# A change to a kernel

A Trainium2 kernel in raw Bass. Each change is traced through the code before it is run; then its result is given, and at the end why.

## The inputs

From the reference program:

~~~python
kernel_name = 'mk_recurrent_d2_jaxref_r8_5fe01c'
~~~

The reference program's inputs, by name, type and shape:

~~~text
L0_attn_x: float32 [32, 256, 128]
L0_attn_time_decay: float32 [128, 1]
L0_attn_time_first: float32 [128, 1]
L0_attn_time_mix: float32 [1, 1, 128]
L0_attn_Wk: float32 [128, 128]
L0_attn_Wv: float32 [128, 128]
L0_attn_Wr: float32 [128, 128]
L0_attn_Wo: float32 [128, 128]
L0_ffn_k0: bool [256, 512]
L0_ffn_k1: bool [512, 512]
L0_ffn_k2: bool [512, 128]
L0_ffn_s0: float32 []
L0_ffn_s1: float32 []
L0_ffn_s2: float32 []
L1_attn_W_in: float32 [128, 512]
L1_attn_conv_w: float32 [256, 1, 4]
L1_attn_conv_b: float32 [256]
L1_attn_W_x: float32 [256, 288]
L1_attn_W_dt: float32 [16, 256]
L1_attn_b_dt: float32 [256]
L1_attn_W_out: float32 [256, 128]
L1_ffn_shared_up: float32 [2, 64, 128]
L1_ffn_shared_down: float32 [2, 128, 64]
L1_ffn_routed_up: float32 [16, 64, 128]
L1_ffn_routed_down: float32 [16, 128, 64]
L1_ffn_router_w: float32 [16, 128]
~~~

## The kernel

This version passes the check below. Parts that the changes do not touch are left out, as marked.

~~~python
from contextlib import ExitStack
import math
import concourse.bass as bass
from concourse import mybir
ALU = mybir.AluOpType
ACT = mybir.ActivationFunctionType
AX = mybir.AxisListType
F32 = mybir.dt.float32
F16 = mybir.dt.float16
BF16 = mybir.dt.bfloat16
U8 = mybir.dt.uint8
P = 128
EPS = 1e-5
ARENA = 25 * 1024
WK_EPS = 1e-9
K_CAP = 60.0
SP_CAP = 30.0
XS = 2.0 ** 11
W0S = 2.0 ** -4
W1S = 2.0 ** -9
FS = 4.0 * 2.0 ** 2
ZS = 2.0 ** -21
SEM_NAMES = """
# ... lines 24 to 33 left out
def build(nc, A, out):
    B, T, C = A["L0_attn_x"].shape
    SEQ = 512 // T
    N = SEQ * T
    J = N // P
    G = B * T // N
    F = A["L0_ffn_k0"].shape[1]
    FC = F // P
    POOLED = 2
    DI = A["L1_attn_W_in"].shape[1] // 2
    IC = DI // P
    DS = A["L1_attn_W_dt"].shape[0]
    TAPS = A["L1_attn_conv_w"].shape[2]
    NR, E, _ = A["L1_ffn_routed_up"].shape
    NS = A["L1_ffn_shared_up"].shape[0]
    TOP_K = 4
    UC = (NS + NR) * E // P
    RC = NR * E // P
    assert G % 2 == 0
    GP = 3
    GV = RC - GP
    I_IN, I_UP, I_RW, I_WX, I_DT, I_CW, I_CB = range(7)
    NSC = 7
    XC_S, C_FAC, B_FAC, D_FAC = range(4)
    x_d = A["L0_attn_x"].rearrange("b t c -> (b t) c").rearrange("(g p j) c -> g p (j c)", p=P, j=J)
    out_d = out.rearrange("b t c -> (b t) c").rearrange("(g p j) c -> g p (j c)", p=P, j=J)
    with ExitStack() as ctx:
        def sb(name, shape, dt=F32):
            return ctx.enter_context(nc.sbuf_tensor(name, shape, dt))
        sem = {n: ctx.enter_context(nc.semaphore(n)) for n in SEM_NAMES}
        bank = [ctx.enter_context(nc.psum_tensor(f"bank{i}", [P, 512], F32)) for i in range(8)]
# ... lines 65 to 97 left out
        upH = sb("upH", [P, UC * P], F16)
        upL = sb("upL", [P, UC * P], F16)
        rwH = sb("rwH", [P, NR], F16)
        rwL = sb("rwL", [P, NR], F16)
        w_inH = sb("w_inH", [P, 2 * DI], F16)
        w_inL = sb("w_inL", [P, 2 * DI], F16)
# ... lines 104 to 107 left out
        xinv = sb("xinv", [P, 3])
# ... lines 109 to 123 left out
        xn = sb("xn", [P, J, P])
        xh = sb("xh", [P, N], F16)
        xl = sb("xl", [P, N], F16)
        thf = sb("thf", [P, N])
        gp = sb("gp", [P, N])
        sg = sb("sg", [P, N])
        prev = sb("prev", [P, SEQ, T])
# ... lines 131 to 135 left out
        def tile(layer, shape, dt=F32):
            size = math.prod(shape[1:]) * (2 if dt in (F16, BF16) else 4) // 4
            flat = arena[0:shape[0], used[layer]:used[layer] + size]
            used[layer] += size
            flat = flat if dt == F32 else flat.bitcast(dt)
            names = "abcd"[:len(shape) - 1]
            if len(names) == 1:
                return flat
            return flat.rearrange(f"p ({' '.join(names)}) -> p {' '.join(names)}", **dict(zip(names, shape[1:])))
# ... lines 145 to 180 left out
        cr = tile(1, [P, IC, N])
        bx = tile(1, [P, IC, N])
        H = tile(1, [P, IC, N])
        yb = tile(1, [P, IC, N])
# ... lines 185 to 211 left out
        WQ_ALL, WA_ALL, WK_ALL, WB_ALL = (16 * len(w) for w in (loads_q, loads_a, loads_k, loads_b))
# ... lines 213 to 218 left out
        UB, NB = len(up_b), len(up_b) + len(dn_b)
        assert len(up_b[-1]) == 2 and len(dn_b[-1]) == 1
        b_T, b_K, b_V, b_RX, b_Z0, b_Z1, b_S, b_F = bank
        q_T, q_Q, _, _, _, _, q_S, q_F = bank
        q_D = (bank[2], bank[3])
        q_U = (bank[4], bank[5])
        b_Z = ((b_K, b_V, b_Z0, b_Z1), (b_Z0, b_Z1, b_Z0, b_Z1))
        block = ctx.enter_context(nc.Block())
        def after(eng, semaphore, value):
            if not (isinstance(value, int) and value <= 0):
                eng.wait_ge(semaphore, value)
        def has(n):
            return not isinstance(n, int) or 0 <= n < G
        def at_most(n):
            return min(n, G) if isinstance(n, int) else n
        def bodies(eng, body, between={}):
            def peeled(n):
                body(n)
                if n in between:
                    between[n]()
            for n in range(3):
                peeled(n)
            with eng.Fori(3, G - 1) as n:
                body(n)
            for n in range(G - 1, G + 2):
                peeled(n)
        def paired(eng, body):
            for n in range(3):
                body(n, n % 2)
            with eng.Fori(0, (G - 4) // 2) as i:
                body(2 * i + 3, 1)
                body(2 * i + 4, 0)
            for n in range(G - 1, G + 2):
                body(n, n % 2)
        TAP_ORDER = ((0, 0), (0, 1), (1, 0), (0, 2), (1, 1), (1, 2))
        CONV_AT = {kt: i + 1 for i, kt in enumerate(TAP_ORDER)}
        CONV_DONE = [CONV_AT[k, TAPS - 2] for k in range(IC)]
        def xs_of(n):
            return x_all[:, bass.ds(n * N, N)]
        def seqs(ap):
            return ap.rearrange("p (s t) -> p s t", s=SEQ)
        @block.sync
        def _(sp):
            sp.dma_start(xs_of(0), x_d[0]).then_inc(sem["x_loaded"], 16)
            for dst, src in loads_q:
                sp.dma_start(dst, src).then_inc(sem["wq_loaded"], 16)
            sp.wait_ge(sem["x_loaded"], 16)
            sp.dma_start(xs_of(1), x_d[1]).then_inc(sem["x_loaded"], 16)
            sp.wait_ge(sem["rank_clear"], 2)
            for dst, src in loads_b:
                sp.dma_start(dst, src, allow_slow_non_contiguous=dst.shape[1] == IC).then_inc(sem["wb_loaded"], 16)
            with sp.Fori(2, G) as n:
                sp.wait_ge(sem["x_loaded"], n * 16)
                sp.dma_start(xs_of(n), x_d[bass.ds(n, 1)].rearrange("g p f -> (g p) f")).then_inc(sem["x_loaded"], 16)
            def store(n):
                sp.wait_ge(sem["b_out"], n + 1)
                dst = out_d[n] if isinstance(n, int) else out_d[bass.ds(n, 1)].rearrange("g p f -> (g p) f")
                sp.dma_start(dst, xs_of(n)).then_inc(sem["stored"], 16)
            for n in range(3):
                store(n)
            with sp.Fori(3, G) as n:
                store(n)
            sp.wait_ge(sem["stored"], 16 * G)
        @block.gpsimd
        def _(pool):
# ... lines 284 to 308 left out
            def normalise(n, ph):
                for step in range(3):
                    normalise_step(n, ph, step)
# ... lines 312 to 347 left out
            def spread_of_rows(n):
                pool.wait_ge(sem["b_stat"], n + 1)
                g.tensor_tensor(ve[:, :], mv[:, :, 1], epsc[:, :], ALU.add).then_inc(sem["b_vareps"], 1)
                pool.wait_ge(sem["b_vareps"], n + 1)
                g.tensor_tensor(rstd[:, :], ve[:, :], neghalf[:, :], ALU.pow).then_inc(sem["b_rstd"], 1)
            def constants():
                pool.wait_ge(sem["absmax_ready"], NSC)
                g.partition_all_reduce(amax[:, :], amax[:, :], P, bass.bass_isa.ReduceOp.max).then_inc(sem["absmax_all"], 1)
            bodies(pool, layer0, {1: constants, G - 1: lambda: spread_of_rows(0)})
            def spread_gates(n):
                wide = [P, J, NR, P // NR]
                pool.wait_ge(sem["b_gt"], n + 1)
                pool.wait_ge(sem["b_rs"], n + 1)
                after(pool, sem["b_gtT"], n)
                g.tensor_tensor(gx[:, :, :, :], gt[:, :, :].unsqueeze(3).to_broadcast(wide),
                                rs[:, :].unsqueeze(2).unsqueeze(3).to_broadcast(wide), ALU.mult).then_inc(sem["b_gx"], 1)
            def layer1(n):
                f, m = n, n - 1
                if has(m):
                    for c in range(GV, RC):
                        pool.wait_ge(sem["b_act"], UC * m + c + 2)
                        after(pool, sem["b_down"], UC * m)
                        pool.wait_ge(sem["b_gate"], m + 1)
                        g.tensor_tensor(prod[:, c, :], act[:, c + 1, :], gate[:, :], ALU.mult).then_inc(sem["b_actp"], 1)
                if has(f) and has(f + 1):
                    spread_of_rows(f + 1)
                if has(f):
                    spread_gates(f)
                if has(m):
                    for k in range(IC):
                        pool.wait_ge(sem["b_cr"], IC * m + k + 1)
                        pool.wait_ge(sem["b_scan"], IC * m + k + 1)
                        after(pool, sem["b_s"], m)
                        g.tensor_tensor(yb[:, k, :], H[:, k, :], cr[:, k, :], ALU.mult).then_inc(sem["b_y"], 1)
            bodies(pool, layer1)
        @block.scalar
        def _(actv):
# ... lines 385 to 390 left out
            actv.wait_ge(sem["chan_ready"], 1)
            a.activation(tch[:, 1:2], tch[:, 0:1], ACT.Exp, scale=-1.0).then_inc(sem["chan_ready"], 1)
            a.activation(tch[:, 2:3], chan[:, 1:2], ACT.Exp).then_inc(sem["chan_ready"], 1)
            actv.wait_ge(sem["mix_ready"], 1)
            def high(layer, n, j):
                actv.wait_ge(sem[("a_z0", "a_z1")[layer]], FC * n + j + 1)
                if layer:
                    after(actv, sem["a_f"], n)
                src = b_Z[layer][j][:, :]
                if layer and j < POOLED:
                    after(actv, sem["a_low"], POOLED * n)
                    a.activation(relu[:, j, :], src, ACT.Relu).then_inc(sem["a_relu"], 1)
                    actv.wait_ge(sem["a_relu"], POOLED * n + j + 1)
                    src = relu[:, j, :]
                a.activation(hh[:, layer, j, :], src, ACT.Relu).then_inc(sem[("a_hi0", "a_hi1")[layer]], 1)
            def layer0(n):
                f, m = n, n - 1
                if has(f):
                    actv.wait_ge(sem["a_xnT"], f + 1)
                    after(actv, sem["a_xm"], f)
                    a.activation(prev[:, :, 1:T], seqs(b_T[:, :])[:, :, 0:T - 1], ACT.Copy,
                                 scale=tch[:, 3:4]).then_inc(sem["a_prev"], 1)
                    after(actv, sem["a_z0"], FC * f)
                    a.activation(xh[:, :], b_T[:, :], ACT.Copy, scale=XS).then_inc(sem["a_xh"], 1)
# ... lines 415 to 429 left out
                if has(f):
                    actv.wait_ge(sem["a_kv"], f + 1)
                    after(actv, sem["a_wkv"], f)
                    a.activation(kvc[:, :], kv[:, :], ACT.Copy, scale=tch[:, 2:3]).then_inc(sem["a_kvc"], 1)
                    actv.wait_ge(sem["a_r"], f + 1)
                    a.activation(thr[:, :], b_RX[:, :], ACT.Tanh, scale=0.5).then_inc(sem["a_thr"], 1)
                    high(0, f, 0)
                    actv.wait_ge(sem["a_thr"], f + 1)
                    after(actv, sem["a_ysr"], f)
                    a.activation(sr[:, :], thr[:, :], ACT.Copy, scale=0.5, bias=0.5).then_inc(sem["a_sr"], 1)
                    high(0, f, 1)
                    high(0, f, 2)
                    high(0, f, 3)
                if has(m):
                    actv.wait_ge(sem["a_f"], m + 1)
                    after(actv, sem["a_gp"], m)
                    if isinstance(m, int) and m == 0:
                        actv.wait_ge(sem["const_done"], 1)
                    a.activation(thf[:, :], b_F[:, :], ACT.Tanh, scale=c3[:, 2:3]).then_inc(sem["a_thf"], 1)
            def weights():
                turned_high(0)
                actv.wait_ge(sem["scales_ready"], 1)
                for i in range(UB):
                    actv.wait_ge(sem["prep_turned"], i + 1)
                    w = min(UC * P - 4 * i * P, 4 * P)
                    last = a.activation(upH[:, 4 * i * P:4 * i * P + w], (b_K, b_V)[i % 2][:, 0:w], ACT.Copy,
                                        scale=wsc[:, I_UP:I_UP + 1])
                    if i == UB - 1:
                        last = a.activation(rwH[:, :], (b_K, b_V)[i % 2][:, w:w + NR], ACT.Copy, scale=wsc[:, I_RW:I_RW + 1])
                    last.then_inc(sem["prep_high"], 1)
            def turned_high(n):
                actv.wait_ge(sem["b_xnT"], n + 1)
                after(actv, sem["b_up"], UC * n)
                a.activation(xh[:, :], q_T[:, :], ACT.Copy, scale=XS).then_inc(sem["b_xh"], 1)
            bodies(actv, layer0, {G: weights})
            GELU_SET, EXP_SET, SILU_SET = "gelu_and_others", "natural_log_exp_and_others", "silu_and_others"
            def layer1(n, par):
                f, m, t = n, n - 1, n - 2
                def gates_out():
                    actv.wait_ge(sem["b_gtT"], m + 1)
                    after(actv, sem["b_actg"], GV * m)
                    after(actv, sem["b_actp"], GP * m)
                    a.activation(gate[:, :], q_Q[:, :], ACT.Copy).then_inc(sem["b_gate"], 1)
                def ffn_silu():
                    actv.wait_ge(sem["b_down"], UC * (t + 1))
                    after(actv, sem["b_sg"], t)
                    a.activation(gp[:, :], q_F[:, :], ACT.Silu).then_inc(sem["b_g"], 1)
                def conv_input(k):
                    actv.wait_ge(sem["b_xin"], IC * f + k + 1)
                    after(actv, sem["b_conv"], IC * f * (TAPS - 1))
                    after(actv, sem["b_xc"], IC * f)
                    a.activation(u[:, k, :], q_U[k][:, :], ACT.Identity, scale=cws[:, k, TAPS - 1:TAPS],
                                 bias=cb[:, k:k + 1]).then_inc(sem["b_u0"], 1)
                def res_silu(k):
                    actv.wait_ge(sem["b_res"], IC * f + k + 1)
                    if has(t):
                        actv.wait_ge(sem["b_cr"], IC * t + k + 1)
                    a.activation(r[:, par, k, :], (q_T, q_S)[k][:, :], ACT.Silu,
                                 scale=xinv[:, I_IN:I_IN + 1]).then_inc(sem["b_r"], 1)
                def high_z():
                    actv.wait_ge(sem["b_z"], m + 1)
                    after(actv, sem["b_b"], m)
                    a.activation(z[:, :], q_D[0][:, :], ACT.Copy, scale=ZS).then_inc(sem["b_zh"], 1)
                def step_size(k):
                    actv.wait_ge(sem["b_d"], IC * m + k + 1)
                    after(actv, sem["b_delta"], IC * m)
                    a.activation(xdt[:, k, :], q_D[1 - k][:, :], ACT.Identity, scale=fac[:, D_FAC:D_FAC + 1],
                                 bias=bdt[:, k:k + 1]).then_inc(sem["b_xdt"], 1)
                def conv_silu(k):
                    actv.wait_ge(sem["b_conv"], IC * f * (TAPS - 1) + CONV_DONE[k])
                    if has(t):
                        actv.wait_ge(sem["b_bx"], IC * t + IC)
                    a.activation(xc[:, par, k, :], u[:, k, :], ACT.Silu).then_inc(sem["b_xc"], 1)
                def exponential(k):
                    actv.wait_ge(sem["b_xdt"], IC * m + k + 1)
                    a.activation(e_[:, k, :], xdt[:, k, :], ACT.Exp).then_inc(sem["b_e"], 1)
                def logarithm(k):
                    actv.wait_ge(sem["b_em"], IC * m + k + 1)
                    a.activation(e_[:, k, :], e_[:, k, :], ACT.Ln, bias=1.0).then_inc(sem["b_ln"], 1)
                def high_xc(k):
                    actv.wait_ge(sem["b_xc"], IC * f + k + 1)
                    after(actv, sem["b_c"], IC * f)
                    a.activation(xch[:, k, :], xc[:, par, k, :], ACT.Copy, scale=fac[:, XC_S:XC_S + 1]).then_inc(sem["b_xch"], 1)
                def gelu(c):
                    actv.wait_ge(sem["b_up"], UC * f + c + 1)
                    if has(m):
                        if c > GV:
                            actv.wait_ge(sem["b_actp"], GP * m + c - GV)
                        elif c:
                            actv.wait_ge(sem["b_actg"], GV * m + c)
                        else:
                            actv.wait_ge(sem["b_down"], UC * m + 1)
                    a.activation(act[:, c, :], q_U[c % 2][:, :], ACT.Gelu, scale=xinv[:, I_UP:I_UP + 1]).then_inc(sem["b_act"], 1)
                if has(m):
                    gates_out()
                if has(t):
                    ffn_silu()
                if has(f):
                    conv_input(0)
                    conv_input(1)
                if has(m):
                    high_z()
                    step_size(0)
                if has(f):
                    res_silu(0)
# ... lines 535 to 544 left out
                if has(f):
                    actv.wait_ge(sem["b_lg"], f + 1)
                    after(actv, sem["b_gt"], f)
                    a.activation(pe_[:, :, 0:NR], lg[:, :, :], ACT.Exp, scale=xinv[:, I_RW:I_RW + 1]).then_inc(sem["b_pe"], 1)
                    high_xc(0)
                if has(m):
# ... lines 551 to 556 left out
                    high_xc(1)
                    for c in range(2, UC):
                        gelu(c)
                if has(f) and has(f + 1):
                    turned_high(f + 1)
                a.preload_act_table_set(SILU_SET)
            a.preload_act_table_set(SILU_SET)
            paired(actv, layer1)
        @block.vector
        def _(dve):
            v = nc.vector
            steps = [0]
            def link(ins):
                steps[0] += 1
                ins.then_inc(sem["chain"], 1)
                dve.wait_ge(sem["chain"], steps[0])
            def row_stats(n):
                for j in range(J):
                    last = v.bn_stats(st[:, j, :], x_all[:, bass.ds(n * N + j * P, P)])
                last.then_inc(sem["bn_done"], 1)
            def row_moments(ready):
                for j in range(J):
                    last = v.bn_aggr(mv[:, j, :], st[:, j, :])
                last.then_inc(ready, 1)
# ... lines 581 to 584 left out
            def links(*instructions):
                for ins in instructions:
                    steps[0] += 1
                    ins.then_inc(sem["chain"], 1)
                dve.wait_ge(sem["chain"], steps[0])
            dve.wait_ge(sem["wa_loaded"], WA_ALL)
            v.tensor_scalar(tch[:, 3:4], chan[:, 2:3], -1.0, 1.0, ALU.mult, ALU.add).then_inc(sem["mix_ready"], 1)
# ... lines 592 to 608 left out
            def low(layer, n, j):
                dve.wait_ge(sem[("a_hi0", "a_hi1")[layer]], FC * n + j + 1)
                v.scalar_tensor_tensor(hl[:, layer, j, :], b_Z[layer][j][:, :], 0.0, hh[:, layer, j, :],
                                       ALU.max, ALU.subtract).then_inc(sem[("a_lo0", "a_lo1")[layer]], 1)
# ... lines 613 to 674 left out
            def magnitudes():
                flat = "p a b -> p (a b)"
                dve.wait_ge(sem["wb_loaded"], WB_ALL)
                dve.wait_ge(sem["const_ready"], 9)
                for i, w in ((I_IN, w_in[:, :]), (I_UP, up_n[:, :, :].rearrange(flat)), (I_RW, rw_n[:, :]),
                             (I_WX, wx[:, :, :].rearrange(flat)), (I_DT, wdt[:, :]),
                             (I_CW, cw[:, :, :].rearrange(flat)), (I_CB, cb[:, :])):
                    v.tensor_reduce(amax[0:w.shape[0], i:i + 1], w, AX.X, ALU.max,
                                    apply_absolute_value=True).then_inc(sem["absmax_ready"], 1)
            def col(t, i):
                return t[:, i:i + 1]
# ... lines 686 to 688 left out
                def pow2_of(dst, src):
                    return v.tensor_scalar(dst.bitcast(mybir.dt.int32), src.bitcast(mybir.dt.int32), 0x7F800000,
                                           None, ALU.bitwise_and)
# ... lines 692 to 716 left out
                def halves(high, low, src, factor):
                    link(v.tensor_scalar(high, src, factor, None, ALU.mult))
                    return v.scalar_tensor_tensor(low, src, factor, high, ALU.mult, ALU.subtract)
# ... lines 720 to 751 left out
                        last = v.scalar_tensor_tensor(rwL[:, :], ps[:, w:w + NR], col(wsc, I_RW), rwH[:, :],
                                                      ALU.mult, ALU.subtract)
                    last.then_inc(sem["prep_out"], 1)
            def turned_low(n):
                dve.wait_ge(sem["b_xh"], n + 1)
                after(dve, sem["b_up"], UC * n)
                v.scalar_tensor_tensor(xl[:, :], q_T[:, :], XS, xh[:, :], ALU.mult, ALU.subtract).then_inc(sem["b_xl"], 1)
            def normalised(n):
                dve.wait_ge(sem["b_rstd"], n + 1)
                after(dve, sem["b_xnT"], n)
                for j in range(J):
                    last = v.tensor_scalar(xn[:, j, :], x_all[:, bass.ds(n * N + j * P, P)], mv[:, j, 0:1],
                                           rstd[:, j:j + 1], ALU.subtract, ALU.mult)
                last.then_inc(sem["b_xn"], 1)
# ... lines 766 to 780 left out
            def gates(n):
                dve.wait_ge(sem["b_rep"], n + 1)
                v.tensor_tensor(gt[:, :, :], pe_[:, :, 0:NR], rep[:, :, 0:NR], ALU.subtract).then_inc(sem["b_gt"], 1)
            def conv(n, k, t):
                if t == 0:
                    dve.wait_ge(sem["b_u0"], IC * n + k + 1)
                else:
                    dve.wait_ge(sem["b_conv"], IC * n * (TAPS - 1) + CONV_AT[k, t - 1])
                back = TAPS - 1 - t
                uk = seqs(u[:, k, :])[:, :, back:]
                v.scalar_tensor_tensor(uk, seqs(q_U[k][:, :])[:, :, 0:T - back], cws[:, k, t:t + 1], uk, ALU.mult, ALU.add)\
                    .then_inc(sem["b_conv"], 1)
            def layer1(n, par):
                f, m, t = n, n - 1, n - 2
                ahead = has(f) and has(f + 1)
                def gated(c):
                    dve.wait_ge(sem["b_act"], UC * m + c + 2)
                    after(dve, sem["b_down"], UC * m)
                    dve.wait_ge(sem["b_gate"], m + 1)
                    v.tensor_tensor(prod[:, c, :], act[:, c + 1, :], gate[:, :],
                                    ALU.mult).then_inc(sem["b_actg"], 1)
                def low_z():
                    dve.wait_ge(sem["b_zh"], m + 1)
                    v.scalar_tensor_tensor(z[32:64, :], q_D[0][32:64, :], ZS, z[32:64, :], ALU.mult,
                                           ALU.subtract).then_inc(sem["b_zl"], 1)
                def cap(k):
                    dve.wait_ge(sem["b_e"], IC * m + k + 1)
                    v.tensor_scalar(e_[:, k, :], e_[:, k, :], math.exp(SP_CAP), None, ALU.min).then_inc(sem["b_em"], 1)
                def softplus(k):
                    dve.wait_ge(sem["b_ln"], IC * m + k + 1)
                    v.tensor_tensor(delta[:, k, :], xdt[:, k, :], e_[:, k, :], ALU.max).then_inc(sem["b_delta"], 1)
                def output_weight(k):
                    dve.wait_ge(sem["b_c"], IC * m + k + 1)
                    dve.wait_ge(sem["b_r"], IC * m + k + 1)
                    after(dve, sem["b_y"], IC * m)
                    v.scalar_tensor_tensor(cr[:, k, :], q_D[1 - k][:, :], fac[:, C_FAC:C_FAC + 1], r[:, 1 - par, k, :],
                                           ALU.mult, ALU.mult).then_inc(sem["b_cr"], 1)
                def low_xc(k):
                    dve.wait_ge(sem["b_xch"], IC * f + k + 1)
                    v.scalar_tensor_tensor(xcl[:, k, :], xc[:, par, k, :], fac[:, XC_S:XC_S + 1], xch[:, k, :],
                                           ALU.mult, ALU.subtract).then_inc(sem["b_xcl"], 1)
                def scan_input(k):
                    v.scalar_tensor_tensor(bx[:, k, :], q_T[:, :], fac[:, B_FAC:B_FAC + 1], xc[:, 1 - par, k, :],
                                           ALU.mult, ALU.mult).then_inc(sem["b_bx"], 1)
                def state(k):
                    dve.wait_ge(sem["b_bx"], IC * m + k + 1)
                    dve.wait_ge(sem["b_delta"], IC * m + k + 1)
                    after(dve, sem["b_y"], IC * m)
                    for s in range(SEQ):
                        w = slice(s * T, (s + 1) * T)
                        last = v.tensor_tensor_scan(H[:, k, w], delta[:, k, w], bx[:, k, w], 0.0, ALU.mult, ALU.add)
                    last.then_inc(sem["b_scan"], 1)
                if ahead:
                    if isinstance(f, int) and f == G - 2:
                        dve.wait_ge(sem["a_x1"], G)
                    row_stats(f + 1)
                if has(t):
                    dve.wait_ge(sem["b_g"], t + 1)
                    dve.wait_ge(sem["b_s"], t + 1)
                    after(dve, sem["b_sgT"], t)
                    v.tensor_tensor(sg[:, :], q_S[:, :], gp[:, :], ALU.mult).then_inc(sem["b_sg"], 1)
                if has(f):
                    lp = q_Q[:, 0:J * NR].rearrange("p (j r) -> p j r", r=NR)
                    if ahead:
                        dve.wait_ge(sem["bn_done"], G + f + 2)
# ... lines 846 to 849 left out
                if has(f):
                    dve.wait_ge(sem["b_mx"], f + 1)
                    after(dve, sem["b_pe"], f)
                    v.tensor_tensor(lg[:, :, :], lp, mx[:, :].unsqueeze(2).to_broadcast([P, J, NR]),
                                    ALU.subtract).then_inc(sem["b_lg"], 1)
                if has(m):
                    gated(0)
                if has(f):
                    for k, tap in TAP_ORDER[:3]:
                        conv(f, k, tap)
                if has(m):
                    low_z()
                if has(f):
                    for k, tap in TAP_ORDER[3:]:
                        conv(f, k, tap)
                if ahead:
                    normalised(f + 1)
                if has(m):
                    gated(1)
                    gated(2)
                    output_weight(0)
                    gated(3)
                    cap(0)
                    cap(1)
                    output_weight(1)
# ... lines 875 to 878 left out
                    dve.wait_ge(sem["b_sgT"], t + 1)
                    v.tensor_tensor(xs_of(t), xs_of(t), q_Q[:, :], ALU.add).then_inc(sem["b_out"], 1)
                if has(m):
                    gated(4)
                    dve.wait_ge(sem["b_b"], m + 1)
                    scan_input(0)
                    scan_input(1)
                    softplus(0)
                    softplus(1)
                    state(0)
                    state(1)
                if has(f):
                    low_xc(0)
                    low_xc(1)
                if ahead:
                    turned_low(f + 1)
            paired(dve, layer1)
        @block.tensor
        def _(pe):
            def mm(ps, lhsT, rhs, start=True, stop=True):
                return nc.tensor.matmul(ps, lhsT, rhs, start=start, stop=stop)
            def split3(ps, wh, wl, h, l):
                mm(ps, wh, h, True, False)
                mm(ps, wh, l, False, False)
                return mm(ps, wl, h, False, True)
            def turn_rows(ps):
                for j in range(J):
                    last = nc.tensor.transpose(ps[:, j::J], xn[:, j, :], ident[:, :])
                return last
            def turn_back(ps):
                for j in range(J):
                    last = nc.tensor.transpose(ps[:, j * P:(j + 1) * P], sg[:, j::J], ident[:, :])
                return last
# ... lines 912 to 916 left out
            def layer0(n):
                f, m, t = n, n - 1, n - 2
                def hidden0(j):
                    if j < 2:
                        pe.wait_ge(sem[("a_ek", "a_kv")[j]], f + 1)
                    elif has(m):
                        pe.wait_ge(sem["a_lo1"], (FC - POOLED) * m + j - POOLED + 1)
                    mm(b_Z[0][j][:, :], w0[:, j * P:(j + 1) * P], xh[:, :], True, False)
                    mm(b_Z[0][j][:, :], w0[:, j * P:(j + 1) * P], xl[:, :], False, True).then_inc(sem["a_z0"], 1)
                def hidden1(j):
                    if j < 2:
                        pe.wait_ge(sem["a_lo0"], FC * m + FC)
                    else:
                        pe.wait_ge(sem["a_relu"], POOLED * m + j - 1)
                    for k in range(FC):
                        w = w1[:, k, j * P:(j + 1) * P]
                        mm(b_Z[1][j][:, :], w, hh[:, 0, k, :], k == 0, False)
                        last = mm(b_Z[1][j][:, :], w, hl[:, 0, k, :], False, k == FC - 1)
                    last.then_inc(sem["a_z1"], 1)
# ... lines 936 to 979 left out
                if has(m):
                    pe.wait_ge(sem["a_y"], m + 1)
                    after(pe, sem["a_sg"], m)
                    mm(b_S[:, :], wsqT[:, 3, :], ya[:, :]).then_inc(sem["a_s"], 1)
            def weights():
                pe.wait_ge(sem["b_xn"], 1)
                turn_rows(q_T).then_inc(sem["b_xnT"], 1)
                for i, batch in enumerate(batches):
                    if i >= 2:
                        pe.wait_ge(sem["prep_out"], i - 1)
                    col = 0
                    for src, width in batch:
                        rows, cols = src.shape[0], src.shape[1]
                        last = nc.tensor.transpose((b_K, b_V)[i % 2][0:cols, col:col + rows], src, ident[0:rows, 0:rows])
                        col += rows
                    last.then_inc(sem["prep_turned"], 1)
            bodies(pe, layer0, {G: weights})
            def xc_product(ps, wh, wl, i):
                w = slice(i * P, (i + 1) * P)
                for k in range(IC):
                    mm(ps[:, :], wh[:, k, w], xch[:, k, :], k == 0, False)
                    mm(ps[:, :], wh[:, k, w], xcl[:, k, :], False, False)
                    last = mm(ps[:, :], wl[:, k, w], xch[:, k, :], False, k == IC - 1)
                return last
            def layer1(n, par):
                f, m, t = n, n - 1, n - 2
                def product_in(ps, i):
                    w = slice(i * P, (i + 1) * P)
                    return split3(ps[:, :], w_inH[:, w], w_inL[:, w], xh[:, :], xl[:, :])
                def conv_in(i):
                    if has(m):
                        pe.wait_ge(sem["b_act"], UC * m + UC - 1 + i)
                    product_in(q_U[i], i).then_inc(sem["b_xin"], 1)
                def residual_in(i):
                    if i == 0:
                        after(pe, sem["b_bx"], IC * m)
                    elif has(t):
                        pe.wait_ge(sem["b_sg"], t + 1)
                    product_in((q_T, q_S)[i], IC + i).then_inc(sem["b_res"], 1)
                def low_rank():
                    after(pe, sem["b_cr"], IC * m)
                    for k in range(IC):
                        mm(q_D[0][:, :], s1W[:, k, :], xch[:, k, :], k == 0, False)
                        last = mm(q_D[0][:, :], s1W[:, k, :], xcl[:, k, :], False, k == IC - 1)
                    last.then_inc(sem["b_z"], 1)
                def steps(i):
                    pe.wait_ge(sem["b_zl"], m + 1)
                    mm(q_D[1 - i][:, :], s2W[:, i * P:(i + 1) * P], z[:, :]).then_inc(sem["b_d"], 1)
                def output_weights(i):
                    pe.wait_ge(sem["b_xdt"], IC * m + i + 1)
                    xc_product(q_D[1 - i], wcH, wcL, i).then_inc(sem["b_c"], 1)
                def expert_in(c):
                    if c >= 2:
                        pe.wait_ge(sem["b_act"], UC * f + c - 1)
                    else:
                        pe.wait_ge(sem["b_conv"], IC * f * (TAPS - 1) + CONV_DONE[c])
                    w = slice(c * P, (c + 1) * P)
                    split3(q_U[c % 2][:, :], upH[:, w], upL[:, w], xh[:, :], xl[:, :]).then_inc(sem["b_up"], 1)
                def expert_out(c):
                    if c > GV:
                        pe.wait_ge(sem["b_actp"], GP * m + c - GV)
                    elif c:
                        pe.wait_ge(sem["b_actg"], GV * m + c)
                    else:
                        pe.wait_ge(sem["b_act"], UC * m + 1)
                        after(pe, sem["b_g"], m)
                    h = prod[:, c - 1, :] if c else act[:, 0, :]
                    mm(q_F[:, :], dnT[:, c * P:(c + 1) * P], h, c == 0, c == UC - 1).then_inc(sem["b_down"], 1)
                def gates_turned():
                    pe.wait_ge(sem["b_gx"], f + 1)
                    pe.wait_ge(sem["b_lg"], f + 1)
                    if has(t):
                        pe.wait_ge(sem["b_out"], t + 1)
                    for j in range(J):
                        last = nc.tensor.transpose(q_Q[:, j::J], gx[:, j, :, :].rearrange("p r i -> p (r i)"), ident[:, :])
                    last.then_inc(sem["b_gtT"], 1)
                if has(f):
                    pe.wait_ge(sem["b_xl"], f + 1)
                    conv_in(0)
                    conv_in(1)
                    after(pe, sem["b_gate"], f)
                    for j in range(J):
                        ps = q_Q[:, j * NR:(j + 1) * NR]
                        mm(ps, xh[:, j::J], rwH[:, :], True, False)
                        mm(ps, xl[:, j::J], rwH[:, :], False, False)
                        last = mm(ps, xh[:, j::J], rwL[:, :], False, True)
                    last.then_inc(sem["b_rout"], 1)
                if has(m):
                    pe.wait_ge(sem["b_xcl"], IC * m + IC)
                    low_rank()
                if has(f):
                    residual_in(0)
                    residual_in(1)
                if has(t):
                    pe.wait_ge(sem["b_sg"], t + 1)
                    if has(f):
# ... lines 1076 to 1080 left out
                    turn_back(q_Q).then_inc(sem["b_sgT"], 1)
                if has(m):
                    expert_out(0)
                    steps(0)
                    steps(1)
                    expert_out(1)
                    output_weights(0)
                    output_weights(1)
                    if has(f):
                        pe.wait_ge(sem["b_r"], IC * f + 1)
                    else:
                        pe.wait_ge(sem["b_bx"], IC * m)
                    mm(q_T[:, :], s2B[:, :], z[:, :]).then_inc(sem["b_b"], 1)
                    expert_out(2)
                    expert_out(3)
# ... lines 1096 to 1099 left out
                for c in range(2, UC):
# ... lines 1101 to 1103 left out
                        expert_out(c)
                    if has(f) and c == 5:
                        gates_turned()
                    if has(f) and has(f + 1) and c == 6:
                        pe.wait_ge(sem["b_xn"], f + 2)
                        if has(m):
                            pe.wait_ge(sem["b_bx"], IC * m + IC)
                        else:
                            pe.wait_ge(sem["b_r"], IC * f + 1)
                        turn_rows(q_T).then_inc(sem["b_xnT"], 1)
                if has(m):
                    pe.wait_ge(sem["b_y"], IC * m + IC)
                    if has(f):
                        pe.wait_ge(sem["b_r"], IC * f + IC)
                    for k in range(IC):
                        last = mm(q_S[:, :], w_out[:, k, :], yb[:, k, :], k == 0, k == IC - 1)
                    last.then_inc(sem["b_s"], 1)
            pe.wait_ge(sem["a_x1"], G)
            pe.wait_ge(sem["prep_out"], NB)
            pe.wait_ge(sem["prep_sbuf"], 1)
            paired(pe, layer1)
_INS = ["L0_attn_x", "L0_attn_time_decay", "L0_attn_time_first", "L0_attn_time_mix", "L0_attn_Wk", "L0_attn_Wv",
# ... lines 1126 to 1129 left out
def kernel(**inputs):
# ... lines 1131 to 1136 left out
    for name in _INS:
# ... lines 1138 to 1141 left out
        args[name] = nc.dram_tensor(f"in_{name}", a.shape, _mybir.dt.from_np(a.dtype), kind="ExternalInput").ap()
    out = nc.dram_tensor("out_0", inputs["L0_attn_x"].shape, F32, kind="ExternalOutput").ap()
# ... lines 1144 to 1147 left out
~~~

## The check

Each version is built for the chip and then run in the instruction-level simulator with its race detector on. The run must end, and the outputs must be finite and agree with the reference within bounds. A version can fail by a data race, a semaphore race, a deadlock, NaN or inf, wrong values, a read of memory that it has not written, or a refusal by the build. The simulator fills memory that was never written with NaN and refuses most reads of bytes that still belong to an earlier tile.

## Change 1, to the kernel above

~~~diff
--- before.py
+++ after.py
@@ -124,6 +124,8 @@
         xn = sb("xn", [P, J, P])
         xh = sb("xh", [P, N], F16)
         xl = sb("xl", [P, N], F16)
+        xh_ = sb("xh_", [P, N], F16)
+        xl_ = sb("xl_", [P, N], F16)
         thf = sb("thf", [P, N])
         gp = sb("gp", [P, N])
         sg = sb("sg", [P, N])
@@ -364,7 +366,7 @@
             def layer1(n):
                 f, m = n, n - 1
                 if has(m):
-                    for c in range(GV, RC):
+                    for c in range(GP):
                         pool.wait_ge(sem["b_act"], UC * m + c + 2)
                         after(pool, sem["b_down"], UC * m)
                         pool.wait_ge(sem["b_gate"], m + 1)
@@ -373,12 +375,6 @@
                     spread_of_rows(f + 1)
                 if has(f):
                     spread_gates(f)
-                if has(m):
-                    for k in range(IC):
-                        pool.wait_ge(sem["b_cr"], IC * m + k + 1)
-                        pool.wait_ge(sem["b_scan"], IC * m + k + 1)
-                        after(pool, sem["b_s"], m)
-                        g.tensor_tensor(yb[:, k, :], H[:, k, :], cr[:, k, :], ALU.mult).then_inc(sem["b_y"], 1)
             bodies(pool, layer1)
         @block.scalar
         def _(actv):
@@ -457,18 +453,18 @@
                     if i == UB - 1:
                         last = a.activation(rwH[:, :], (b_K, b_V)[i % 2][:, w:w + NR], ACT.Copy, scale=wsc[:, I_RW:I_RW + 1])
                     last.then_inc(sem["prep_high"], 1)
-            def turned_high(n):
+            def turned_high(n, par=0, ps=q_T):
                 actv.wait_ge(sem["b_xnT"], n + 1)
-                after(actv, sem["b_up"], UC * n)
-                a.activation(xh[:, :], q_T[:, :], ACT.Copy, scale=XS).then_inc(sem["b_xh"], 1)
+                after(actv, sem["b_up"], UC * (n - 1))
+                a.activation((xh, xh_)[par][:, :], ps[:, :], ACT.Copy, scale=XS).then_inc(sem["b_xh"], 1)
             bodies(actv, layer0, {G: weights})
             GELU_SET, EXP_SET, SILU_SET = "gelu_and_others", "natural_log_exp_and_others", "silu_and_others"
             def layer1(n, par):
                 f, m, t = n, n - 1, n - 2
                 def gates_out():
-                    actv.wait_ge(sem["b_gtT"], m + 1)
-                    after(actv, sem["b_actg"], GV * m)
-                    after(actv, sem["b_actp"], GP * m)
+                    actv.wait_ge(sem["b_gtT"], f + 1)
+                    after(actv, sem["b_actg"], GV * f)
+                    after(actv, sem["b_actp"], GP * f)
                     a.activation(gate[:, :], q_Q[:, :], ACT.Copy).then_inc(sem["b_gate"], 1)
                 def ffn_silu():
                     actv.wait_ge(sem["b_down"], UC * (t + 1))
@@ -513,22 +509,21 @@
                 def gelu(c):
                     actv.wait_ge(sem["b_up"], UC * f + c + 1)
                     if has(m):
-                        if c > GV:
-                            actv.wait_ge(sem["b_actp"], GP * m + c - GV)
+                        if c > GP:
+                            actv.wait_ge(sem["b_actg"], GV * m + c - GP)
                         elif c:
-                            actv.wait_ge(sem["b_actg"], GV * m + c)
+                            actv.wait_ge(sem["b_actp"], GP * m + c)
                         else:
                             actv.wait_ge(sem["b_down"], UC * m + 1)
                     a.activation(act[:, c, :], q_U[c % 2][:, :], ACT.Gelu, scale=xinv[:, I_UP:I_UP + 1]).then_inc(sem["b_act"], 1)
-                if has(m):
-                    gates_out()
                 if has(t):
                     ffn_silu()
+                if has(m):
+                    high_z()
                 if has(f):
                     conv_input(0)
                     conv_input(1)
                 if has(m):
-                    high_z()
                     step_size(0)
                 if has(f):
                     res_silu(0)
@@ -557,8 +552,9 @@
                     high_xc(1)
                     for c in range(2, UC):
                         gelu(c)
-                if has(f) and has(f + 1):
-                    turned_high(f + 1)
+                        if c == 5 and has(f + 1):
+                            turned_high(f + 1, 1 - par, q_D[1])
+                    gates_out()
                 a.preload_act_table_set(SILU_SET)
             a.preload_act_table_set(SILU_SET)
             paired(actv, layer1)
@@ -752,10 +748,10 @@
                         last = v.scalar_tensor_tensor(rwL[:, :], ps[:, w:w + NR], col(wsc, I_RW), rwH[:, :],
                                                       ALU.mult, ALU.subtract)
                     last.then_inc(sem["prep_out"], 1)
-            def turned_low(n):
+            def turned_low(n, par=0, ps=q_T):
                 dve.wait_ge(sem["b_xh"], n + 1)
-                after(dve, sem["b_up"], UC * n)
-                v.scalar_tensor_tensor(xl[:, :], q_T[:, :], XS, xh[:, :], ALU.mult, ALU.subtract).then_inc(sem["b_xl"], 1)
+                after(dve, sem["b_up"], UC * (n - 1))
+                v.scalar_tensor_tensor((xl, xl_)[par][:, :], ps[:, :], XS, (xh, xh_)[par][:, :], ALU.mult, ALU.subtract).then_inc(sem["b_xl"], 1)
             def normalised(n):
                 dve.wait_ge(sem["b_rstd"], n + 1)
                 after(dve, sem["b_xnT"], n)
@@ -830,6 +826,11 @@
                         w = slice(s * T, (s + 1) * T)
                         last = v.tensor_tensor_scan(H[:, k, w], delta[:, k, w], bx[:, k, w], 0.0, ALU.mult, ALU.add)
                     last.then_inc(sem["b_scan"], 1)
+                def output(k):
+                    dve.wait_ge(sem["b_cr"], IC * m + k + 1)
+                    dve.wait_ge(sem["b_scan"], IC * m + k + 1)
+                    after(dve, sem["b_s"], m)
+                    v.tensor_tensor(yb[:, k, :], H[:, k, :], cr[:, k, :], ALU.mult).then_inc(sem["b_y"], 1)
                 if ahead:
                     if isinstance(f, int) and f == G - 2:
                         dve.wait_ge(sem["a_x1"], G)
@@ -839,6 +840,8 @@
                     dve.wait_ge(sem["b_s"], t + 1)
                     after(dve, sem["b_sgT"], t)
                     v.tensor_tensor(sg[:, :], q_S[:, :], gp[:, :], ALU.mult).then_inc(sem["b_sg"], 1)
+                if has(m):
+                    low_z()
                 if has(f):
                     lp = q_Q[:, 0:J * NR].rearrange("p (j r) -> p j r", r=NR)
                     if ahead:
@@ -852,23 +855,19 @@
                     after(dve, sem["b_pe"], f)
                     v.tensor_tensor(lg[:, :, :], lp, mx[:, :].unsqueeze(2).to_broadcast([P, J, NR]),
                                     ALU.subtract).then_inc(sem["b_lg"], 1)
-                if has(m):
-                    gated(0)
                 if has(f):
                     for k, tap in TAP_ORDER[:3]:
                         conv(f, k, tap)
-                if has(m):
-                    low_z()
                 if has(f):
                     for k, tap in TAP_ORDER[3:]:
                         conv(f, k, tap)
                 if ahead:
                     normalised(f + 1)
                 if has(m):
-                    gated(1)
-                    gated(2)
+                    gated(GP)
+                    gated(GP + 1)
                     output_weight(0)
-                    gated(3)
+                    gated(GP + 2)
                     cap(0)
                     cap(1)
                     output_weight(1)
@@ -879,19 +878,22 @@
                     dve.wait_ge(sem["b_sgT"], t + 1)
                     v.tensor_tensor(xs_of(t), xs_of(t), q_Q[:, :], ALU.add).then_inc(sem["b_out"], 1)
                 if has(m):
-                    gated(4)
                     dve.wait_ge(sem["b_b"], m + 1)
                     scan_input(0)
                     scan_input(1)
+                    gated(GP + 3)
+                    gated(GP + 4)
                     softplus(0)
                     softplus(1)
                     state(0)
                     state(1)
+                    output(0)
+                    output(1)
                 if has(f):
                     low_xc(0)
                     low_xc(1)
                 if ahead:
-                    turned_low(f + 1)
+                    turned_low(f + 1, 1 - par, q_D[1])
             paired(dve, layer1)
         @block.tensor
         def _(pe):
@@ -1003,9 +1005,10 @@
                 return last
             def layer1(n, par):
                 f, m, t = n, n - 1, n - 2
+                XH, XL = (xh, xh_)[par], (xl, xl_)[par]
                 def product_in(ps, i):
                     w = slice(i * P, (i + 1) * P)
-                    return split3(ps[:, :], w_inH[:, w], w_inL[:, w], xh[:, :], xl[:, :])
+                    return split3(ps[:, :], w_inH[:, w], w_inL[:, w], XH[:, :], XL[:, :])
                 def conv_in(i):
                     if has(m):
                         pe.wait_ge(sem["b_act"], UC * m + UC - 1 + i)
@@ -1034,12 +1037,12 @@
                     else:
                         pe.wait_ge(sem["b_conv"], IC * f * (TAPS - 1) + CONV_DONE[c])
                     w = slice(c * P, (c + 1) * P)
-                    split3(q_U[c % 2][:, :], upH[:, w], upL[:, w], xh[:, :], xl[:, :]).then_inc(sem["b_up"], 1)
+                    split3(q_U[c % 2][:, :], upH[:, w], upL[:, w], XH[:, :], XL[:, :]).then_inc(sem["b_up"], 1)
                 def expert_out(c):
-                    if c > GV:
-                        pe.wait_ge(sem["b_actp"], GP * m + c - GV)
+                    if c > GP:
+                        pe.wait_ge(sem["b_actg"], GV * m + c - GP)
                     elif c:
-                        pe.wait_ge(sem["b_actg"], GV * m + c)
+                        pe.wait_ge(sem["b_actp"], GP * m + c)
                     else:
                         pe.wait_ge(sem["b_act"], UC * m + 1)
                         after(pe, sem["b_g"], m)
@@ -1053,6 +1056,9 @@
                     for j in range(J):
                         last = nc.tensor.transpose(q_Q[:, j::J], gx[:, j, :, :].rearrange("p r i -> p (r i)"), ident[:, :])
                     last.then_inc(sem["b_gtT"], 1)
+                if has(m):
+                    pe.wait_ge(sem["b_xcl"], IC * m + IC)
+                    low_rank()
                 if has(f):
                     pe.wait_ge(sem["b_xl"], f + 1)
                     conv_in(0)
@@ -1060,15 +1066,16 @@
                     after(pe, sem["b_gate"], f)
                     for j in range(J):
                         ps = q_Q[:, j * NR:(j + 1) * NR]
-                        mm(ps, xh[:, j::J], rwH[:, :], True, False)
-                        mm(ps, xl[:, j::J], rwH[:, :], False, False)
-                        last = mm(ps, xh[:, j::J], rwL[:, :], False, True)
+                        mm(ps, XH[:, j::J], rwH[:, :], True, False)
+                        mm(ps, XL[:, j::J], rwH[:, :], False, False)
+                        last = mm(ps, XH[:, j::J], rwL[:, :], False, True)
                     last.then_inc(sem["b_rout"], 1)
-                if has(m):
-                    pe.wait_ge(sem["b_xcl"], IC * m + IC)
-                    low_rank()
                 if has(f):
                     residual_in(0)
+                if has(m):
+                    steps(0)
+                    steps(1)
+                if has(f):
                     residual_in(1)
                 if has(t):
                     pe.wait_ge(sem["b_sg"], t + 1)
@@ -1081,8 +1088,6 @@
                     turn_back(q_Q).then_inc(sem["b_sgT"], 1)
                 if has(m):
                     expert_out(0)
-                    steps(0)
-                    steps(1)
                     expert_out(1)
                     output_weights(0)
                     output_weights(1)
@@ -1104,13 +1109,10 @@
                         expert_out(c)
                     if has(f) and c == 5:
                         gates_turned()
-                    if has(f) and has(f + 1) and c == 6:
+                    if has(f) and has(f + 1) and c == 4:
                         pe.wait_ge(sem["b_xn"], f + 2)
-                        if has(m):
-                            pe.wait_ge(sem["b_bx"], IC * m + IC)
-                        else:
-                            pe.wait_ge(sem["b_r"], IC * f + 1)
-                        turn_rows(q_T).then_inc(sem["b_xnT"], 1)
+                        after(pe, sem["b_cr"], IC * (m + 1))
+                        turn_rows(q_D[1]).then_inc(sem["b_xnT"], 1)
                 if has(m):
                     pe.wait_ge(sem["b_y"], IC * m + IC)
                     if has(f):
~~~

### Trace

1. The diff in order:
- `xh_`, `xl_`: two new F16 [P, N] buffers, 2 KiB more per partition.
- Pool: products now `range(GP)`; the `yb` product is removed.
- ACT: `turned_high` takes a parity and a bank and waits `b_up` at `UC*(n-1)`. `gates_out` moves to the end of the `has(f)` part with index f. `gelu` swaps `b_actp`/`b_actg`. `high_z` moves ahead of `conv_input`. `turned_high(f+1)` moves after `gelu(5)` and reads `q_D[1]`.
- DVE: `turned_low` changes likewise, `output(k)` is added, `low_z` moves earlier, and `gated` runs over GP..GP+4.
- PE: `XH/XL` by parity, `low_rank` first, `steps` between the two residuals, `expert_out` waits swapped, and `turn_rows(q_D[1])` at c == 4 with a `b_cr` wait in place of `b_bx`/`b_r`.

2. Sizes. The old DVE ran `gated(0)` to `gated(4)`, so GV = 5. With GP = 3, RC = 8. `expert_out(c)` uses `prod[:, c-1, :]` for c = 1..UC-1, so UC = 9. `len(up_b[-1]) == 2` (one up block plus rw, four blocks a batch) agrees.

3. Are the swapped product counts right? Pool makes products 0..2 and DVE 3..7. `gelu(3)` waits `b_actp` 3m+3, product 2, which read act 3. `gelu(4)` waits `b_actg` 5m+1, product 3, which read act 4. `gelu(8)` waits 5m+5, product 7. `expert_out` uses the same numbers for `prod`. The indices match.

4. Does the gate order hold? `gates_out` in iteration n waits `b_gtT` n+1, `b_actg` 5n and `b_actp` 3n: at n = 0 the latter two are skipped, and at n = 1 they are 5 and 3, the products of tile 0, made in iteration 1. The router's `after(pe, sem["b_gate"], f)` keeps it off q_Q until gate f-1 has been read. At n = G the count is already G. The waits before `turn_back` are partly left out.

5. Parity of xh. Iteration 0 reads `xh`, filled by `turned_high(0)` with its defaults; iteration 0 fills `xh_` (1 - 0), and iteration 1 has par 1 and reads `xh_`. In the loop, 2i+3 is odd with par 1. Overwriting in iteration n waits `b_up` at 9n, when every reader of tile n-1 (conv, router, residual, expert) has passed in PE order. `xl_` has the same guard.

6. Bank q_D[1]. `turn_rows(q_D[1])` waits `b_cr` IC*(m+1), so both `output_weight` reads of tile m are done; before them `step_size(0)` has read it, by `b_xdt`. At n = 0 that wait is skipped, and `a_x1` G precedes layer 1. ACT reads after `b_xnT`, DVE after `b_xh`, and PE next writes it in `steps(0)`, after `pe.wait_ge(sem["b_xl"], f + 1)`. At n = G no turn was made. The bank is ordered.

7. Bank q_D[0] and z. `low_rank` waits `b_cr` IC*m, the last reads of tile m-1. `high_z` waits `b_z` and `b_b` m; `low_z` waits `b_zh`; `steps` waits `b_zl`. These are ordered.

8. Bank q_T. The removed `b_r`/`b_bx` waits guarded the turn in q_T, which has left. `residual_in(0)` at n = 1 waits `b_bx` 0, thus nothing; the n = 0 reader is `res_silu(0)`. The `b_xl` 2 wait leads back through `b_xh` 2 to `turned_high(1)`, later on ACT than `res_silu(0)`, and ScalarE's queue is strict FIFO. Later trips have the `b_bx` wait. That closes q_T through an indirect chain.

9. `turned_high` has moved, so what else did the `b_xl` chain order? Before, it stood after all of `for c in range(2, UC): gelu(c)`; `b_xl` n+1 therefore implied `gelu(8)` of tile n-1. Now it stands after `gelu(5)`, so `b_xl` implies only gelus 0..5.
`conv_in(i)` waits `pe.wait_ge(sem["b_act"], UC * m + UC - 1 + i)` and writes `q_U[i]`. At n = 1, m = 0: `conv_in(0)` waits `b_act` 8, so gelus 0..7 are done. `gelu(c)` reads `q_U[c % 2]`: `gelu(7)` reads q_U[1], `gelu(8)` reads q_U[0]. `conv_in(0)` writes q_U[0], bank 4, with only gelu 7 assured. The ninth increment is awaited by `conv_in(1)`, one step too late.

10. Is `gelu(8)` ordered before `conv_in(0)` by another way? PE waits between `expert_in(8)` of tile m and that write, at a middle trip, beside the `b_cr` IC*m wait in `low_rank`, which is of the older tile:
- `expert_out(8)`: `b_actg` of the older tile.
- `b_y`: DVE `output`, which waits `b_cr`, `b_scan`, `b_s`.
- `b_r`: `res_silu`, earlier on ACT than the gelus.
- `b_xcl`: DVE `low_xc`, from `b_xch`, before `gelu(2)` on ACT.
- `b_xl`: from `b_xh`, after `gelu(5)`.
- `b_act` 9m+8: gelu 7.
None follows `gelu(8)`. `b_gate`, whose `gates_out` does follow it, is awaited only after both `conv_in` calls. Unseen lines in the c loop stand before `expert_out(c)`; `expert_in(8)` itself must precede `gelu(8)` by `b_up`, and no left-out line lies from there to the next `conv_in(0)` except possibly beside `expert_out(8)`, where the room is that of the visible guards.
So TensorE may write bank 4 while ScalarE reads the same bank and partitions. The Trainium skill states for PSUM that such a pair of engines on one bank and quadrant must be kept apart by semaphores, and the hardware does not arbitrate. From n = 1 to n = G-1 the pair stands unordered.

11. Deadlock? ACT at `turned_high(f+1)` needs `b_xnT` from PE c == 4, which needs `b_xn` (DVE `normalised`), `b_cr` (DVE, needing `b_c`, `b_e`) and `gelu(2)` for `expert_in(4)`; none needs `gelu(6)`. `gelu(7)` needs `gated(GP+3)`, after `b_b`, issued by PE before the loop. `b_gtT` needs `b_gx` and `b_out`, neither behind `gates_out`. No cycle shows.

12. `output(k)` on DVE waits its own `b_scan` and `b_cr`, and `b_s` m; PE waits `b_y`. `xn` is rewritten only after `b_xnT` f+1. All are SBUF F32 operands and legal. The space total cannot be formed.

13. Weighing. Counts, parity, q_D, q_T and progress hold. The missing order is between `gelu(8)` reading q_U[0] and the next `conv_in(0)` writing it, formerly supplied by the place of `turned_high`. It first appears at n = 1. Values may well come out right in timing, but the race detector should report the unordered pair. The forecast is a data race on that PSUM bank.

Verdict before the run: it fails with a data race (chance of passing: 8 in 100).

### Result

The version failed with a data race.

~~~text
PsumBankConflict: PSUM bank conflict (core 0): Activation READ(bank4) and the earlier PE WRITE(bank4) both use PSUM bank 4, partitions 0-31, and nothing orders them: the earlier instruction is PE instruction #1053 and engine Activation is only synchronized with PE instructions through #1046.
Prior Instruction I-3182 :  PE Matmult out=[dt.float32@bank4_set:[[512, 128], [1, 512]]] in=[dt.float16@xh__set:[[512, 128], [1, 512]], dt.float16@w_inL_set:[[512, 128], [1, 128]]] start_tensor_calc=False stop_tensor_calc=True tile_size=(128, 128) tile_position=(0, 0)  update:S[b_xin]++1
Current Instruction I-752 : ACT Activation wait:S[b_up]>=9 out=[dt.float32@arena_set+11516:[[25600, 128], [1, 512]]] in=[dt.float32@bank4_set:[[512, 128], [1, 512]], 0, dt.float32@xinv_set+1:[[3, 128], [1, 1]], 0] func=ActivationFunctionType.Gelu  update:S[b_act]++1
~~~

## Trying a fix

Step 9 found it: PE #1053, the `b_xin` matmul of `conv_in(0)` reading `xh_`, meets the ACT Gelu waiting `b_up` >= 9, `gelu(8)`, on bank 4. Both `conv_in` calls must wait for all `UC` gelus of tile m; the early `turned_high` may then stay.

~~~diff
--- before.py
+++ after.py
@@ -1012,5 +1012,5 @@
                 def conv_in(i):
                     if has(m):
-                        pe.wait_ge(sem["b_act"], UC * m + UC - 1 + i)
+                        pe.wait_ge(sem["b_act"], UC * m + UC)
                     product_in(q_U[i], i).then_inc(sem["b_xin"], 1)
                 def residual_in(i):
~~~

At n = 1 `conv_in(0)` now waits for `b_act` 9, which only `gelu(8)` supplies, and later trips wait for 9m+9. `gelu(8)` needs `b_up` 9m+9 and products of the tile before, all issued earlier, so no cycle arises. `conv_in(1)` keeps its count. The printed guards of the other banks hold on a recount; the risk left is a second fault beside the left-out waits before `turn_back`, or one first met in a later trip. Chance of passing: 86 in 100.

The patched version passed the check.

The run confirms the added wait and meets no second fault; nothing was run on a chip. The patch cures the fault: `conv_in(0)` now follows `gelu(8)`, and the overlap of these two is given up. "Both `conv_in` calls must wait for all `UC` gelus" is false for `conv_in(1)`: q_U[1] is last read by `gelu(7)`, so 9m+8 would do; its count stayed 9m+9.

## Why change 1 failed

The deciding rule is on the Trainium skill's PSUM page: a TensorE write and a ScalarE read in one bank × quadrant must be kept apart. The hardware does not arbitrate, raises an error and can return wrong data. An overlapping run on a chip would be harmed (not run).

Before the change, `turned_high(f + 1)` stood after the last gelu on ACT, so the `b_xl` wait covered the one increment that `conv_in(0)` did not count.

The trace in hindsight. The forecast before the first run was right. Step 9 decided it, and step 10 ruled out the other printed waits. Recounted: RC = 8, UC = 9, `gelu(8)` waits 5m+5, and the xh overwrite in iteration n waits `b_up` 9n.

Step 10 rested partly on left-out lines beside `expert_out(8)`, and step 4 on those before `turn_back`. The message settles the doubt of step 10: nothing orders the pair. The progress argued in step 11 is borne out by the patched version, which keeps every move of the change and passes.

To carry over. When an instruction moves earlier in an engine's queue, list what the waits on its semaphore used to imply about the instructions it now precedes. For each of several alternating PSUM banks, find its last reader and check that the bank's next writer is ordered after that reader, by the count it waits for or by another chain.
